# A change to a kernel

A Trainium2 kernel in raw Bass for eight cores. Each change is traced through the code before it is run; then its result is given, and at the end why.

## The inputs

From the reference program:

~~~python
kernel_name = 'mk_prb_d1_jaxref_1024_c130fe'
def setup_inputs(seed: int = 0):
    np.random.seed(seed)
    _w = jnp.asarray
    def _L0_attn_setup():
        import jax, jax.numpy as jnp
        import numpy as np
        import math
        DIM = 1024
        THETA = 10000.0
        def rope_cos_sin(seq_len, dim, dtype=jnp.float32):
            inv = 1.0 / THETA ** (jnp.arange(0, dim, 2, dtype=jnp.float32) / dim)
            t = jnp.arange(seq_len, dtype=jnp.float32)
            ang = jnp.outer(t, inv)
            return (jnp.cos(ang).astype(dtype), jnp.sin(ang).astype(dtype))
        def apply_rotary(x, cos, sin):
            B, S, D = x.shape
            xr = x[..., 0::2]
            xi = x[..., 1::2]
            or_ = xr * cos - xi * sin
            oi_ = xr * sin + xi * cos
            return jnp.stack([or_, oi_], axis=-1).reshape(B, S, D)
        key = jax.random.key(seed)
        ks = jax.random.split(key, 5)
        B, S, D = (4, 2048, DIM)
        x = jax.random.normal(ks[0], (B, S, D), dtype=jnp.float32)
        s = 1.0 / math.sqrt(D)
        wq = jax.random.normal(ks[1], (D, D), dtype=jnp.float32) * s
        wk = jax.random.normal(ks[2], (D, D), dtype=jnp.float32) * s
        wv = jax.random.normal(ks[3], (D, D), dtype=jnp.float32) * s
        wo = jax.random.normal(ks[4], (D, D), dtype=jnp.float32) * s
        return {'x': x, 'wq': wq, 'wk': wk, 'wv': wv, 'wo': wo}
    _L0_attn_in = _L0_attn_setup()
    def _L0_ffn_setup():
        import jax, jax.numpy as jnp
        import numpy as np
        HIDDEN = 1024
        N_ROUTED = 16
        N_SHARED = 2
        TOP_K = 2
        MID_R = HIDDEN // 4
        MID_S = HIDDEN // 2
        key = jax.random.key(seed)
        ks = jax.random.split(key, 8)
        s = 0.02
        return {'x': jax.random.normal(ks[0], (2, 1024, HIDDEN), dtype=jnp.float32), 'router_w': jax.random.normal(ks[1], (HIDDEN, N_ROUTED), dtype=jnp.float32) * s, 'wg_r': jax.random.normal(ks[2], (N_ROUTED, HIDDEN, MID_R), dtype=jnp.float32) * s, 'wu_r': jax.random.normal(ks[3], (N_ROUTED, HIDDEN, MID_R), dtype=jnp.float32) * s, 'wd_r': jax.random.normal(ks[4], (N_ROUTED, MID_R, HIDDEN), dtype=jnp.float32) * s, 'wg_s': jax.random.normal(ks[5], (N_SHARED, HIDDEN, MID_S), dtype=jnp.float32) * s, 'wu_s': jax.random.normal(ks[6], (N_SHARED, HIDDEN, MID_S), dtype=jnp.float32) * s, 'wd_s': jax.random.normal(ks[7], (N_SHARED, MID_S, HIDDEN), dtype=jnp.float32) * s}
    _L0_ffn_in = _L0_ffn_setup()
    _d = {
        "L0_attn_x": _L0_attn_in["x"],
        "L0_attn_wq": _L0_attn_in["wq"],
        "L0_attn_wk": _L0_attn_in["wk"],
        "L0_attn_wv": _L0_attn_in["wv"],
        "L0_attn_wo": _L0_attn_in["wo"],
        "L0_ffn_router_w": _L0_ffn_in["router_w"],
        "L0_ffn_wg_r": _L0_ffn_in["wg_r"],
        "L0_ffn_wu_r": _L0_ffn_in["wu_r"],
        "L0_ffn_wd_r": _L0_ffn_in["wd_r"],
        "L0_ffn_wg_s": _L0_ffn_in["wg_s"],
        "L0_ffn_wu_s": _L0_ffn_in["wu_s"],
        "L0_ffn_wd_s": _L0_ffn_in["wd_s"],
    }
    _x0 = _d["L0_attn_x"]
    _d["L0_attn_x"] = jax.random.normal(jax.random.fold_in(jax.random.key(seed), 1), (8, 4096, 1024), dtype=_x0.dtype)
    del _x0
    return _d
~~~

## The kernel

This version passes the check below. Parts that the changes do not touch are left out, as marked.

~~~python
import math
from contextlib import ExitStack
import numpy as np
import ml_dtypes
import concourse.bass as bass
import concourse.mybir as mybir
from concourse.bass_utils import run_bass_kernel_spmd
F32 = mybir.dt.float32
BF16 = mybir.dt.bfloat16
I32 = mybir.dt.int32
AF = mybir.ActivationFunctionType
ALU = mybir.AluOpType
AX = mybir.AxisListType
BFNP = ml_dtypes.bfloat16
S = 4096
D = 1024
NCH = 8
NE = 16
MID_R = 256
NTT = S // 512
NTOK = S // 128
NRT = 2 * S // 128 + NE - 1
SCALE = 1.0 / 32.0
EPS_LN = 1e-5
EPS_RT = 1e-9
C_ZERO, C_NHALF, C_DESC, C_ROW, C_K, C_T, C_TOK, C_P = 0, 1, 2, 18, 34, 66, 145, 177
NCST = 178
XV, REG, KEEP, END = 16512, 90240, 223360, 229344
class Chain:
    def __init__(self, eng, sem):
        self.eng, self.sem, self.n = eng, sem, 0
    def step(self, inst):
        inst.then_inc(self.sem, 1)
        self.n += 1
    def hold(self):
        self.eng.wait_ge(self.sem, self.n)
def first_plan():
    p = [("N", 0), ("N", 1), ("T", 0), ("N", 2), ("T", 1), ("N", 3), ("T", 2), ("N", 4), ("T", 3),
# ... lines 39 to 47 left out
    for tt in range(2, NTT):
        for m in range(NCH):
            g = 4 * (tt + 1) + m // 2
            if m % 2 == 1 and g + 1 < 4 * min(tt + 2 + m // 7, NTT):
                p.append(("N", g + 1))
            p.append(("GU", tt, m))
            if tt < NTT - 1 and m % 2 == 0:
                p.append(("T", g))
            if tt in (4, 5):
                p.append(("F", 8 * (tt - 4) + m))
            if tt == NTT - 1 and m < 6:
                p.append(("RT", m))
            if m % 2 == 1:
                p.append(("DN", tt - 1, m // 2))
            if tt < NTT - 1 and m % 2 == 1:
                p.append(("R", g))
    p += [("DN", NTT - 1, 0), ("RT", 6), ("DN", NTT - 1, 1), ("RT", 7), ("DN", NTT - 1, 2), ("DN", NTT - 1, 3)]
    return p
def build():
    nc = bass.Bass("TRN2", target_bir_lowering=False)
    root = ExitStack()
    def din(name, shape, dt):
        return nc.dram_tensor(name, shape, dt, kind="ExternalInput").ap()
    def dscr(name, shape, dt):
        return nc.dram_tensor(name, shape, dt).ap()
    x_d = din("x", [S, D], F32)
    wq_d = din("wq", [128, NCH * D], F32)
    wk_d = din("wk", [128, NCH * D], F32)
# ... lines 76 to 87 left out
    out_d = nc.dram_tensor("out", [S + 128, D], F32, kind="ExternalOutput").ap()
    xn_d = dscr("xn_rows", [S + 128, D], BF16)
    q_d = dscr("q_rows", [NTOK, 128, NCH * 128], BF16)
    slot_d = dscr("slots", [128 * NRT, 2], I32)
    def sem(stack, name):
        return stack.enter_context(nc.semaphore(name))
    def sems(stack, name, n):
        return [sem(stack, "%s%d" % (name, i)) for i in range(n)]
    slab = root.enter_context(nc.sbuf_tensor("slab", [128, END - XV], mybir.dt.uint8))
    class Area:
        def __init__(self, at, end):
            self.at, self.end = at, end
        def take(self, name, cols, dt):
            size = -(-cols * (2 if dt == BF16 else 4) // 32) * 32
            t = nc.alloc_sbuf_tensor_at(name, [128, cols], dt, offset=self.at)
            self.at += size
            assert self.at <= self.end, (name, self.at, self.end)
            return t
    keep = Area(KEEP, END)
    sqr = keep.take("squaresS", 3 * 128, BF16)
    ident, ltri, ones = sqr[:, 0:128], sqr[:, 128:256], sqr[:, 256:384]
    rw = keep.take("rwS", NCH * NE, BF16)
    cst = keep.take("cstS", NCST, F32)
# ... lines 111 to 114 left out
    lg_at = keep.at
    lg = keep.take("lgS", NTOK * NE, F32)
    small = keep.take("smallS", 64, F32)
    nc.const_aps.register(F32, 0.0, cst[:, C_ZERO:C_ZERO + 1])
    xv = nc.alloc_sbuf_tensor_at("xvS", [128, 9 * 4096], BF16, offset=XV)
    pall = root.enter_context(nc.psum_tensor("pall", [128, 4096], F32))
    def bank(b):
        return pall[:, b * 512:(b + 1) * 512]
    def bank16(b):
        return bank(b).bitcast(BF16)
    def xnt(tt, c):
        o = (tt + 1) * 4096 + c * 512
        return xv[:, o:o + 512]
    def run_block(tensor, vector, scalar, sync, gpsimd):
        with nc.Block() as block:
            block.tensor(tensor)
            block.vector(vector)
            block.scalar(scalar)
            block.sync(sync)
            block.gpsimd(gpsimd)
    wa_at, wb_at, wvo_at = REG + 65536, REG + 81920, REG + 98304
    stage_at, base_at = REG + 114688, REG + 126976
    def sb_at(name, cols, dt, at):
        return nc.alloc_sbuf_tensor_at(name, [128, cols], dt, offset=at)
# ... lines 139 to 141 left out
    def phase_s():
# ... lines 143 to 148 left out
        wo = sb_at("s_wo", NCH * D, BF16, wb_at)
        xs = [sb_at("s_x%d" % i, D, F32, (wvo_at if i < 4 else wb_at) + 4096 * (i % 4))
              for i in range(8)]
        xs += [sb_at("s_x%d" % (8 + i), D, F32, stage_at + 4096 * i) for i in range(3)]
        xr = [sb_at("s_xr%d" % i, D, BF16, wa_at + 2048 * i) for i in range(8)]
        xr += [sb_at("s_xr%d" % (8 + i), D, BF16, XV + 2048 * i) for i in range(2)]
        th = [sb_at("s_th%d" % i, 512, F32, XV + 4096 + 2048 * i) for i in range(2)]
        dst = [sb_at("s_dst%d" % i, 512, F32, base_at + 2048 * i) for i in range(3)]
        def xb(g):
            return g if g < 8 else 8 + g % 3
        def xrb(g):
            return g if g < 8 else 8 + g % 2
# ... lines 161 to 170 left out
        e16 = [rs.take("s_e%d" % i, 16, F32) for i in range(4)]
        s_c, s_c2 = sem(st, "s_cst"), sem(st, "s_rww")
        s_x, s_xst = sems(st, "s_xl", 11), sems(st, "s_xst", 10)
        s_w = sems(st, "s_wgu", NCH)
        s_wd, s_wv, s_wo, s_kq = sem(st, "s_wdl"), sem(st, "s_wvl"), sem(st, "s_wol"), sem(st, "s_kql")
        s_stat, s_pow, s_norm = sem(st, "s_stat"), sem(st, "s_pow"), sem(st, "s_norm")
        s_tp, s_tev = sem(st, "s_turn"), sem(st, "s_tev")
        s_b1, s_b1e = sem(st, "s_b1"), sem(st, "s_b1e")
        s_g, s_u, s_th, s_h = sem(st, "s_gate"), sem(st, "s_up"), sem(st, "s_tanh"), sem(st, "s_h")
        s_dn, s_dne, s_st = sem(st, "s_dn"), sem(st, "s_dne"), sems(st, "s_store", 3)
        s_own, s_pown = sem(st, "s_own"), sem(st, "s_pown")
        s_abf, s_rank, s_lm, s_ex = sem(st, "s_abf"), sem(st, "s_rank"), sem(st, "s_lm"), sem(st, "s_ex")
        s_pads, s_fill, s_zero = sem(st, "s_pads"), sem(st, "s_fill"), sem(st, "s_zero")
        plan = first_plan()
        gu_no = {p[1:]: i for i, p in enumerate([p for p in plan if p[0] == "GU"])}
        b1_no = {p: i for i, p in enumerate([p for p in plan if p[0] in "RF"])}
        NB1 = len(b1_no)
        def tensor(pe):
            pe.wait_ge(s_c, 32)
            for p in plan:
                if p[0] == "T":
# ... lines 192 to 196 left out
                    for c in range(NCH):
                        mm = pe.matmul(bank16(b)[:, c * 128:c * 128 + 128],
                                       xr[xrb(g)][:, c * 128:c * 128 + 128], ident,
                                       start=True, stop=True, is_transpose=True)
                    mm.then_inc(s_tp, 1)
                elif p[0] == "R":
# ... lines 203 to 226 left out
                elif p[0] == "GU":
# ... lines 228 to 234 left out
                    if q >= 2:
                        pe.wait_ge(s_h, q - 1)
                    for c in range(NCH):
                        mm = pe.matmul(bank(b), wg[:, m * 1024 + c * 128:m * 1024 + c * 128 + 128],
# ... lines 239 to 244 left out
                elif p[0] == "DN":
                    tt, j = p[1:]
                    if tt == 0 and j == 0:
                        pe.wait_ge(s_wd, 16 * NCH)
                    pe.wait_ge(s_h, gu_no[tt, 7] + 1)
                    for h in range(2):
                        d = 8 * tt + 2 * j + h
# ... lines 252 to 258 left out
                        mm.then_inc(s_dn, 1)
                elif p[0] == "RT" and p[1] == 3:
                    pe.wait_ge(s_abf, 1)
                    pe.wait_ge(s_b1e, NB1)
                    pe.matmul(bank(0), ltri, abf[:, :], start=True, stop=False)
                    for t in range(NTOK - 1):
                        n = NTOK - 1 - t
                        src = abf[:, t * NE:(t + 1) * NE].rearrange("p (o e) -> p o e", o=1)
                        pe.matmul(bank(0)[:, (t + 1) * NE:NTOK * NE].rearrange("p (t e) -> p t e", e=NE),
                                  ones, src.to_broadcast([128, n, NE]),
                                  start=False, stop=(t == NTOK - 2))
                    for t in range(NTOK):
                        mm = pe.matmul(bank(1)[:, 0:NE], ones, abf[:, t * NE:(t + 1) * NE],
                                       start=(t == 0), stop=(t == NTOK - 1))
                    mm.then_inc(s_rank, 1)
        def scalar(act):
            act.wait_ge(s_c, 32)
            act.activation(small[:, 60:61], cst[:, C_ZERO:C_ZERO + 1], AF.Tanh)
            for p in plan:
# ... lines 278 to 286 left out
                elif p[0] == "T":
# ... lines 288 to 290 left out
                    act.wait_ge(s_tp, g + 1)
                    act.copy(xv[:, o:o + 4096].rearrange("p (c t) -> p c t", c=NCH)[
                        :, :, (g % 4) * 128:(g % 4) * 128 + 128],
                        bank16(b).rearrange("p (c t) -> p c t", c=NCH)).then_inc(s_tev, 1)
                elif p[0] == "GU":
                    q = gu_no[p[1:]]
                    act.wait_ge(s_g, q + 1)
                    if q >= 2:
                        act.wait_ge(s_h, q - 1)
                    act.activation(th[q % 2][:, :], bank(2 + 2 * (q % 2)), AF.Tanh, scale=0.5
                                   ).then_inc(s_th, 1)
                elif p[0] == "DN":
                    for h in range(2):
                        d = 8 * p[1] + 2 * p[2] + h
                        act.wait_ge(s_dn, d + 1)
                        if d >= 3:
                            act.wait_ge(s_st[d % 3], 16 * (d // 3))
                        act.copy(dst[d % 3][:, :], bank(6 + h)).then_inc(s_dne, 1)
                elif p[0] == "RT" and p[1] == 3:
                    act.wait_ge(s_lm, 1)
                    act.activation(t1[:, :], t1[:, :], AF.Exp)
                    act.activation(v32[3][:, :], v32[3][:, :], AF.Exp).then_inc(s_ex, 1)
        def vector(dve):
            own = Chain(dve, s_own)
            def do(inst):
                own.step(inst)
                own.hold()
            def over_t(v):
                return v.rearrange("p (t o) -> p t o", o=1).to_broadcast([128, NTOK, NE])
            def over_e(v):
                return v.rearrange("p (o e) -> p o e", o=1).to_broadcast([128, NTOK, NE])
            def te(a):
                return a[:, :].rearrange("p (t e) -> p t e", e=NE)
            desc = cst[:, C_DESC:C_DESC + NE]
            tok1 = cst[:, C_TOK:C_TOK + NTOK]
            def best(src, one, m):
                do(dve.reduce_max(m, te(src), AX.X))
                do(dve.tensor_tensor(te(t1), te(src), over_t(m), ALU.is_ge))
                do(dve.tensor_tensor(te(t1), te(t1), over_e(desc), ALU.mult))
                do(dve.reduce_max(v32[2][:, :], te(t1), AX.X))
                do(dve.tensor_tensor(te(one), te(t1), over_t(v32[2][:, :]), ALU.is_equal))
            def route(k):
                own.hold()
                if k == 0:
                    dve.wait_ge(s_norm, NTOK)
                    dve.wait_ge(s_tp, NTOK)
                    dve.wait_ge(s_xst[8], 16 * 12)
                    dve.wait_ge(s_xst[9], 16 * 12)
# ... lines 339 to 409 left out
            for p in plan:
                if p[0] == "N":
                    g = p[1]
                    s, xx = stat[g % 3], xs[xb(g)]
                    dve.wait_ge(s_x[xb(g)], 16 * (1 if g < 8 else (g - 8) // 3 + 1))
                    if g >= 3:
                        dve.wait_ge(s_norm, g - 2)
# ... lines 417 to 433 left out
                elif p[0] == "GU":
                    tt, m = p[1:]
                    q = gu_no[p[1:]]
                    b = 2 + 2 * (q % 2)
                    dve.wait_ge(s_th, q + 1)
                    own.step(dve.scalar_tensor_tensor(th[q % 2][:, :], th[q % 2][:, :], 1.0, bank(b),
                                                      ALU.add, ALU.mult))
                    if tt >= 2 and m == 0:
                        dve.wait_ge(s_dn, 8 * (tt - 1))
                    dve.wait_ge(s_u, q + 1)
                    own.hold()
                    dve.scalar_tensor_tensor(hs[tt % 2][:, m * 512:m * 512 + 512], th[q % 2][:, :], 0.5,
                                             bank(b + 1), ALU.mult, ALU.mult).then_inc(s_h, 1)
                elif p[0] == "RT":
                    if p[1] == 0:
                        dve.wait_ge(s_b1e, NB1)
                    route(p[1])
        def gpsimd(gp):
            pn = 0
            def shared(m):
                gp.dma_start(wg[:, m * 1024:(m + 1) * 1024], wgs_d[m]).then_inc(s_w[m], 16)
                gp.dma_start(wu[:, m * 1024:(m + 1) * 1024], wus_d[m]).then_inc(s_w[m], 16)
            shared(0)
            gp.dma_start(rw[:, :], rw_d).then_inc(s_c2, 16)
            for p in plan:
# ... lines 459 to 471 left out
                elif p[0] == "GU":
                    tt, m = p[1:]
                    q = gu_no[p[1:]]
                    if tt == 0 and m + 4 < NCH:
                        if q:
                            gp.wait_ge(s_g, q)
                        shared(m + 4)
                    elif tt == 1 and m < 4:
                        gp.wait_ge(s_g, q)
                        for k in range(2 * m, 2 * m + 2):
# ... lines 482 to 502 left out
            gp.wait_ge(s_fill, 16)
        def sync(sp):
            def load(g):
                sp.dma_start(xs[xb(g)][:, :], x_d[g * 128:g * 128 + 128, :]).then_inc(s_x[xb(g)], 16)
            load(0)
            sp.dma_start(cst[:, :], cst_d).then_inc(s_c, 16)
            sp.dma_start(sqr[:, :], sq_d).then_inc(s_c, 16)
            for g in range(1, 8):
                load(g)
            for p in plan:
                if p[0] == "N":
                    g = p[1]
                    sp.wait_ge(s_norm, g + 1)
                    if 8 <= g + 3 < NTOK:
                        load(g + 3)
                    sp.dma_start(xn_d[g * 128:g * 128 + 128, :], xr[xrb(g)][:, :]
                                 ).then_inc(s_xst[xrb(g)], 16)
                elif p[0] == "DN":
                    tt, j = p[1:]
                    for h in range(2):
                        d = 8 * tt + 2 * j + h
                        sp.wait_ge(s_dne, d + 1)
                        r = tt * 512 + j * 128
                        sp.dma_start(out_d[r:r + 128, h * 512:h * 512 + 512], dst[d % 3][:, :]
                                     ).then_inc(s_st[d % 3], 16)
            for i in range(8):
                sp.wait_ge(s_xst[i], 16)
            for i in range(2):
                sp.wait_ge(s_xst[8 + i], 16 * 12)
            for i in range(3):
                sp.wait_ge(s_st[i], 16 * len([d for d in range(8 * NTT) if d % 3 == i]))
        run_block(tensor, vector, scalar, sync, gpsimd)
        st.close()
    kall = sb_at("kallS", NTT * 4096, BF16, REG)
    q_first = sb_at("q_first", NCH * 128, BF16, lg_at)
    s_q = sems(root, "ql", 2)
    def phase_p():
        st = ExitStack()
        tab = [sb_at("p_tab%d" % i, 1536, F32, stage_at + 6144 * i) for i in range(2)]
        rot = sb_at("p_rot", 1024, F32, base_at)
        qst = sb_at("p_qst", 1024, BF16, base_at + 4096)
        s_tab, s_qst = sems(st, "p_tab", 2), sem(st, "p_qst")
        s_pair, s_rope, s_v, s_ve = sem(st, "p_pair"), sem(st, "p_rope"), sem(st, "p_v"), sem(st, "p_ve")
        s_own, s_slot, s_back = sem(st, "p_own"), sem(st, "p_slot"), sem(st, "p_back")
        NI = NTT * 4
        pairs = ((0, 1), (2, 3), (6, 7))
# ... lines 549 to 570 left out
        def scalar(act):
            for i in range(NI):
                for h in range(2):
                    act.wait_ge(s_v, 2 * i + h + 1)
                    act.copy(xv[:, i * 1024 + h * 512:i * 1024 + h * 512 + 512], bank(4 + h)
                             ).then_inc(s_ve, 1)
        def vector(dve):
# ... lines 578 to 602 left out
        def gpsimd(gp):
            for n in range(64):
                gp.wait_ge(s_pair, 3 * n // 4 + 1)
                gp.indirect_dma_start(slot_d, bass.IndirectOffsetOnAxis(ap=sidx[:, n:n + 1], axis=0),
                                      rec[:, 2 * n:2 * n + 2], None).then_inc(s_slot, 16)
            gp.wait_ge(s_slot, 16 * 64)
            gp.dma_start(tabl[:, :], slot_d.rearrange("(p t) c -> p (t c)", t=NRT)).then_inc(s_back, 16)
            gp.wait_ge(s_back, 16)
        def sync(sp):
            def table(i):
                sp.dma_start(tab[i % 2][:, :], tab_d[i]).then_inc(s_tab[i % 2], 16)
            table(0)
            table(1)
            for i in range(NI):
                tt, c = i // 4, i % 4
                sp.wait_ge(s_rope, 2 * i + 2)
                if i + 2 < NI:
                    table(i + 2)
                for half in range(2):
                    col = (c + 4 * half) * 128
                    sp.dma_start(q_d[4 * tt:4 * tt + 4, :, col:col + 128].rearrange("t p q -> p t q"),
                                 qst[:, half * 512:half * 512 + 512].rearrange("p (t q) -> p t q", t=4)
                                 ).then_inc(s_qst, 16)
                if i == 3:
                    sp.wait_ge(s_qst, 32 * 4)
                    sp.dma_start(q_first[:, :], q_d[0]).then_inc(s_q[0], 16)
            sp.wait_ge(s_q[0], 16)
            sp.wait_ge(s_qst, 32 * NI)
        run_block(tensor, vector, scalar, sync, gpsimd)
        st.close()
    def phase_a():
        ar = Area(REG + 65536, KEEP)
        sc = ar.take("a_sc", S, F32)
        pr = ar.take("a_pr", S, BF16)
        qb = [q_first, ar.take("a_q1", NCH * 128, BF16)]
        ob = ar.take("a_o", D, F32)
        wgu = [ar.take("a_wgu%d" % i, 2 * NCH * MID_R, BF16) for i in range(2)]
        wdb = [ar.take("a_wd%d" % i, 2 * D, BF16) for i in range(2)]
        xg = [ar.take("a_xg%d" % i, D, BF16) for i in range(2)]
        xgt = ar.take("a_xgt", D, BF16)
        ta = ar.take("a_t", MID_R, F32)
        hh = ar.take("a_h", MID_R, BF16)
        ht = ar.take("a_ht", MID_R, BF16)
        ys = Area(XV + 8 * 8192, REG)
        yb = [ys.take("a_y%d" % i, D, F32) for i in range(2)]
        pt = [ar.take("a_pt%d" % i, 512, BF16) for i in range(3)]
        mx = small[:, 0:8]
        nmx = [small[:, 8 + i:9 + i] for i in range(2)]
        lp = [small[:, 12 + 4 * i:16 + 4 * i] for i in range(2)]
        rl = [small[:, 20 + i:21 + i] for i in range(2)]
        s_x, s_acc = sem(root, "a_xl"), sem(root, "a_acc")
        s_xg, s_wg, s_wd = sems(root, "a_xgl", 2), sems(root, "a_wgl", 2), sems(root, "a_wdl", 2)
        s_qk, s_se, s_mx, s_exp = sem(root, "a_qk"), sem(root, "a_se"), sem(root, "a_mx"), sem(root, "a_exp")
        s_t, s_te, s_av, s_oe, s_rl = sem(root, "a_t_"), sem(root, "a_te"), sem(root, "a_av"), sem(root, "a_oe"), sem(root, "a_rl")
        s_r1, s_r1e, s_r2, s_th, s_h = sem(root, "a_r1"), sem(root, "a_r1e"), sem(root, "a_r2"), sem(root, "a_th"), sem(root, "a_h_")
        s_r3, s_r3e, s_y, s_ye = sem(root, "a_r3"), sem(root, "a_r3e"), sem(root, "a_y_"), sem(root, "a_ye")
        s_own = sem(root, "a_own")
        B0 = 6
        NSTEP = 8 * NTOK + 9
        def stage(n):
            return ((n - B0) // 3, (n - B0) % 3) if n >= B0 else (-1, 0)
        def tensor(pe):
            def weigh(k):
                pe.wait_ge(s_te, k + 1)
                if k % 8 == 0 and k >= 8:
                    pe.wait_ge(s_oe, k // 8)
                for kc in range(4):
                    for h in range(2):
                        o = (4 * (k % 8) + kc) * 1024 + h * 512
                        mm = pe.matmul(bank(4 + h), pt[k % 3][:, kc * 128:kc * 128 + 128],
                                       xv[:, o:o + 512],
                                       start=(k % 8 == 0 and kc == 0), stop=(k % 8 == 7 and kc == 3))
                mm.then_inc(s_av, 1)
            def turn(k):
                pe.wait_ge(s_exp, 4 * (k // 8) + (k % 8) // 2 + 1)
                if k >= 2:
                    pe.wait_ge(s_te, k - 1)
                for kc in range(4):
                    o = (k % 8) * 512 + kc * 128
                    mm = pe.matmul(bank16(2 + k % 2)[:, kc * 128:kc * 128 + 128], pr[:, o:o + 128],
                                   ident, start=True, stop=True, is_transpose=True)
                mm.then_inc(s_t, 1)
            for n in range(NSTEP):
                i, s = n // 8, n % 8
                if i < NTOK:
                    if s == 0:
                        pe.wait_ge(s_q[i % 2], 16 * (i // 2 + 1))
                    if n >= 2:
                        pe.wait_ge(s_se, n - 1)
                    for c in range(NCH):
                        o = s * 4096 + c * 512
                        mm = pe.matmul(bank(n % 2), qb[i % 2][:, c * 128:c * 128 + 128],
                                       kall[:, o:o + 512], start=(c == 0), stop=(c == NCH - 1))
                    mm.then_inc(s_qk, 1)
                if n >= 9 and n < 8 * NTOK:
                    weigh(n - 9)
                if 8 <= n < 8 * NTOK + 8:
                    turn(n - 8)
                if n >= 8 * NTOK:
                    weigh(n - 9)
                t, what = stage(n)
                if what == 0 and 0 <= t <= NRT:
                    if t >= 1:
                        pe.wait_ge(s_r3e, t)
                        pe.wait_ge(s_wd[(t - 1) % 2], 16 * ((t - 1) // 2 + 1))
                        for m in range(2):
                            mm = pe.matmul(bank(7), ht[:, m * 128:m * 128 + 128],
                                           wdb[(t - 1) % 2][:, m * D:m * D + 512],
                                           start=(m == 0), stop=(m == 1))
                        mm.then_inc(s_y, 1)
                    if t < NRT:
                        pe.wait_ge(s_xg[t % 2], 16 * (t // 2 + 1))
                        for c in range(NCH):
                            mm = pe.matmul(bank16(6)[:, c * 128:c * 128 + 128],
                                           xg[t % 2][:, c * 128:c * 128 + 128], ident,
                                           start=True, stop=True, is_transpose=True)
                        mm.then_inc(s_r1, 1)
                elif what == 1 and 0 <= t <= NRT:
                    if t < NRT:
                        pe.wait_ge(s_wg[t % 2], 16 * (t // 2 + 1))
                        pe.wait_ge(s_r1e, t + 1)
                        if t >= 1:
                            pe.wait_ge(s_ye, 2 * t - 1)
                        for c in range(NCH):
                            mm = pe.matmul(bank(7), xgt[:, c * 128:c * 128 + 128],
                                           wgu[t % 2][:, c * 512:(c + 1) * 512],
                                           start=(c == 0), stop=(c == NCH - 1))
                        mm.then_inc(s_r2, 1)
                    if t >= 1:
                        if t < NRT:
                            pe.wait_ge(s_r1e, t + 1)
                        for m in range(2):
                            mm = pe.matmul(bank(6), ht[:, m * 128:m * 128 + 128],
                                           wdb[(t - 1) % 2][:, m * D + 512:m * D + 1024],
                                           start=(m == 0), stop=(m == 1))
                        mm.then_inc(s_y, 1)
                elif what == 2 and 0 <= t < NRT:
                    pe.wait_ge(s_h, t + 1)
                    if t >= 1:
                        pe.wait_ge(s_ye, 2 * t)
                    for m in range(2):
                        mm = pe.matmul(bank16(6)[:, m * 128:m * 128 + 128], hh[:, m * 128:m * 128 + 128],
                                       ident, start=True, stop=True, is_transpose=True)
                    mm.then_inc(s_r3, 1)
        def scalar(act):
            def expo(i, k):
                if k == 0:
                    act.wait_ge(s_mx, i + 1)
                    if i >= 2:
                        act.wait_ge(s_rl, i - 1)
                if i >= 1:
                    act.wait_ge(s_t, 8 * (i - 1) + 2 * k + 2)
                act.activation(pr[:, k * 1024:(k + 1) * 1024], sc[:, k * 1024:(k + 1) * 1024], AF.Exp,
                               bias=nmx[i % 2], accum_out=lp[i % 2][:, k:k + 1]).then_inc(s_exp, 1)
            for n in range(NSTEP):
                i, s = n // 8, n % 8
                t, what = stage(n)
                if s == 0 and 1 <= i <= NTOK:
                    expo(i - 1, 2)
                if s == 1 and 1 <= i <= NTOK:
                    expo(i - 1, 3)
                if what == 0 and 0 <= t <= NRT:
                    if t >= 1:
                        act.wait_ge(s_y, 2 * t - 1)
                        if t >= 3:
                            act.wait_ge(s_acc, 16 * y_done(t - 3))
                        act.copy(yb[(t - 1) % 2][:, 0:512], bank(7)).then_inc(s_ye, 1)
                    if t < NRT:
                        act.wait_ge(s_r1, t + 1)
                        if t >= 1:
                            act.wait_ge(s_r2, t)
                        act.copy(xgt[:, :], bank16(6)).then_inc(s_r1e, 1)
                elif what == 1 and 0 <= t <= NRT:
                    if t < NRT:
                        act.wait_ge(s_r2, t + 1)
                        if t >= 1:
                            act.wait_ge(s_h, t)
                        act.activation(ta[:, :], bank(7)[:, 0:MID_R], AF.Tanh, scale=0.5).then_inc(s_th, 1)
                    if t >= 1:
                        act.wait_ge(s_y, 2 * t)
                        act.copy(yb[(t - 1) % 2][:, 512:1024], bank(6)).then_inc(s_ye, 1)
                if s == 7 and i < NTOK:
                    expo(i, 0)
                    expo(i, 1)
        def vector(dve):
            own = Chain(dve, s_own)
            w_of = tabl[:, :].rearrange("p (t c) -> p t c", c=2)
            for n in range(NSTEP):
                i, s = n // 8, n % 8
                t, what = stage(n)
                if i < NTOK:
                    dve.wait_ge(s_qk, n + 1)
                    if i >= 1:
                        dve.wait_ge(s_exp, 4 * (i - 1) + s // 2 + 1)
                    dve.tensor_scalar(sc[:, s * 512:(s + 1) * 512], bank(n % 2), SCALE, None,
                                      ALU.mult, ALU.max, accum_out=mx[:, s:s + 1]).then_inc(s_se, 1)
                    if s == 7:
                        dve.wait_ge(s_se, n + 1)
                        if i >= 2:
                            dve.wait_ge(s_exp, 4 * (i - 1))
                        dve.reduce_max(nmx[i % 2], mx, AX.X, negate=True).then_inc(s_mx, 1)
                if s == 4 and 1 <= i <= NTOK:
                    dve.wait_ge(s_exp, 4 * i)
                    if i >= 3:
                        dve.wait_ge(s_oe, i - 2)
                    own.step(dve.reduce_sum(rl[(i - 1) % 2], lp[(i - 1) % 2], AX.X))
                    own.hold()
                    dve.reciprocal(rl[(i - 1) % 2], rl[(i - 1) % 2]).then_inc(s_rl, 1)
                if s == 0 and i >= 2:
                    a = i - 2
                    dve.wait_ge(s_av, 8 * a + 8)
                    dve.wait_ge(s_x, 16 * (a + 1))
                    dve.wait_ge(s_rl, a + 1)
                    dve.scalar_tensor_tensor(ob[:, :], pall[:, 4 * 512:6 * 512], rl[a % 2], ob[:, :],
                                             ALU.mult, ALU.add).then_inc(s_oe, 1)
                k = n - 8
                if 0 <= k < 8 * NTOK:
                    dve.wait_ge(s_t, k + 1)
                    if k >= 3:
                        dve.wait_ge(s_av, k - 2)
                    dve.tensor_copy(pt[k % 3][:, :], bank16(2 + k % 2)[:, 0:512]).then_inc(s_te, 1)
                if what == 1 and 0 <= t < NRT:
                    dve.wait_ge(s_th, t + 1)
                    own.step(dve.scalar_tensor_tensor(ta[:, :], ta[:, :], 1.0, bank(7)[:, 0:MID_R],
                                                      ALU.add, ALU.mult))
                    if t >= 1:
                        dve.wait_ge(s_r3, t)
                    own.hold()
                    dve.scalar_tensor_tensor(hh[:, :], ta[:, :], w_of[:, t, 1:2].bitcast(F32),
                                             bank(7)[:, MID_R:2 * MID_R], ALU.mult, ALU.mult
                                             ).then_inc(s_h, 1)
                elif what == 2 and 0 <= t < NRT:
                    dve.wait_ge(s_r3, t + 1)
                    if t >= 1:
                        dve.wait_ge(s_y, 2 * t)
                    dve.tensor_copy(ht[:, :], bank16(6)[:, 0:MID_R]).then_inc(s_r3e, 1)
        added = []
        for n in range(NSTEP):
            t, what = stage(n)
            if n % 8 == 0 and n >= 16:
                added.append(("O", n // 8 - 2))
            if what == 1 and 1 <= t <= NRT:
                added.append(("Y", t - 1))
        def y_done(t):
            return added.index(("Y", t)) + 1
        def o_done(i):
            return added.index(("O", i)) + 1
        def gpsimd(gp):
            row_of = tabl[:, :].rearrange("p (t c) -> p t c", c=2)
            def rows(t):
                gp.indirect_dma_start(xg[t % 2][:, :], None, xn_d,
                                      bass.IndirectOffsetOnAxis(ap=row_of[:, t, 0:1], axis=0)
                                      ).then_inc(s_xg[t % 2], 16)
            def gate_up(t):
                gp.indirect_dma_start(wgu[t % 2][:, :], None, wgu_d,
                                      bass.IndirectOffsetOnAxis(ap=widx[:, t:t + 1], axis=0),
                                      bounds_check=last_row, oob_is_err=False).then_inc(s_wg[t % 2], 16)
            def down(t):
                gp.indirect_dma_start(wdb[t % 2][:, :], None, wdr_d,
                                      bass.IndirectOffsetOnAxis(ap=widx[:, t:t + 1], axis=0),
                                      bounds_check=last_row, oob_is_err=False).then_inc(s_wd[t % 2], 16)
            last_row = gp.to_reg(NE * 128 - 1)
            rows(0)
            gate_up(0)
            rows(1)
            down(0)
            gate_up(1)
            for n in range(NSTEP):
                t, what = stage(n)
                if n % 8 == 0 and n >= 16:
                    i = n // 8 - 2
                    gp.wait_ge(s_oe, i + 1)
                    if o_done(i) > 1:
                        gp.wait_ge(s_acc, 16 * (o_done(i) - 1))
                    gp.dma_start(out_d[i * 128:i * 128 + 128, :], ob[:, :], accum_op=ALU.add
                                 ).then_inc(s_acc, 16)
                if what == 0 and 0 <= t and t + 2 < NRT:
                    gp.wait_ge(s_r1, t + 1)
                    rows(t + 2)
                if what == 1 and 0 <= t <= NRT:
                    if t + 2 < NRT:
                        gp.wait_ge(s_r2, t + 1)
                        gate_up(t + 2)
                    if t >= 1:
                        gp.wait_ge(s_ye, 2 * t)
                        if y_done(t - 1) > 1:
                            gp.wait_ge(s_acc, 16 * (y_done(t - 1) - 1))
                        gp.indirect_dma_start(
                            out_d, bass.IndirectOffsetOnAxis(ap=row_of[:, t - 1, 0:1], axis=0),
                            yb[(t - 1) % 2][:, :], None, compute_op=ALU.add).then_inc(s_acc, 16)
                    if t + 1 < NRT:
                        if t >= 1:
                            gp.wait_ge(s_y, 2 * t)
                        down(t + 1)
            gp.wait_ge(s_acc, 16 * len(added))
        def sync(sp):
            sp.dma_start(qb[1][:, :], q_d[1]).then_inc(s_q[1], 16)
            sp.dma_start(ob[:, :], x_d[0:128, :]).then_inc(s_x, 16)
            for i in range(NTOK):
                if i + 2 < NTOK:
                    sp.wait_ge(s_qk, 8 * (i + 1))
                    sp.dma_start(qb[i % 2][:, :], q_d[i + 2]).then_inc(s_q[i % 2], 16)
                if i >= 1:
                    sp.wait_ge(s_acc, 16 * o_done(i - 1))
                    sp.dma_start(ob[:, :], x_d[i * 128:i * 128 + 128, :]).then_inc(s_x, 16)
        run_block(tensor, vector, scalar, sync, gpsimd)
    phase_s()
    phase_p()
    phase_a()
    root.close()
    return nc
def chunk_major(w):
    C = w.shape[0] // 128
    return np.ascontiguousarray(
        w.reshape(C, 128, w.shape[1]).transpose(1, 0, 2).reshape(128, -1))
def prep_weights(wq, wk, wv, wo, rw, wgr, wur, wdr, wgs, wus, wds):
    f = np.float32
    order = np.concatenate([np.arange(0, D, 2), np.arange(1, D, 2)])
    wgr, wur, wdr = (np.asarray(a, f) for a in (wgr, wur, wdr))
    gu = np.concatenate([wgr.reshape(NE, NCH, 128, MID_R), wur.reshape(NE, NCH, 128, MID_R)], axis=3)
    wgs, wus, wds = (np.asarray(a, f) for a in (wgs, wus, wds))
    def pieces(w):
        a = w.reshape(2, NCH, 128, 4, 128).transpose(0, 3, 2, 1, 4)
        return np.ascontiguousarray(a.reshape(NCH, 128, NCH * 128))
    return {
        "wq": chunk_major(np.ascontiguousarray(np.asarray(wq, f)[order].T)),
        "wk": chunk_major(np.ascontiguousarray(np.asarray(wk, f)[order].T)),
        "wv": chunk_major(np.asarray(wv, f)),
        "wo": chunk_major(np.ascontiguousarray(np.asarray(wo, f).T)),
        "rw": chunk_major(np.asarray(rw, f)),
        "wgu": np.ascontiguousarray(gu.transpose(0, 2, 1, 3).reshape(NE * 128, 2 * NCH * MID_R)),
        "wdr": np.ascontiguousarray(
            wdr.reshape(NE, 2, 128, D).transpose(0, 2, 1, 3).reshape(NE * 128, 2 * D)),
        "wgs": pieces(wgs),
# ... lines 937 to 939 left out
def host_constants():
# ... lines 941 to 951 left out
    cst[:, C_T:C_T + NRT] = np.arange(NRT)
    cst[:, C_TOK:C_TOK + NTOK] = np.arange(NTOK) * 128 + np.arange(128)[:, None] + 1
    cst[:, C_P] = np.arange(128)
    return {"cst": cst, "zeros": np.zeros((128, D), np.float32), "squares": squares.astype(BFNP), "tab": np.ascontiguousarray(tab)}
_NC_CACHE = {}
def get_nc():
    if "nc" not in _NC_CACHE:
        _NC_CACHE["nc"] = build()
    return _NC_CACHE["nc"]
# ... lines 961 to 979 left out
~~~

## The check

Each version is built for the chip and then run in the instruction-level simulator with its race detector on. The run must end, and the outputs must be finite and agree with the reference within bounds. A version can fail by a data race, a semaphore race, a deadlock, NaN or inf, wrong values, a read of memory that it has not written, or a refusal by the build. The simulator fills memory that was never written with NaN and refuses most reads of bytes that still belong to an earlier tile.

## Change 1, to the kernel above

~~~diff
--- before.py
+++ after.py
@@ -639,13 +639,13 @@
         wgu = [ar.take("a_wgu%d" % i, 2 * NCH * MID_R, BF16) for i in range(2)]
         wdb = [ar.take("a_wd%d" % i, 2 * D, BF16) for i in range(2)]
         xg = [ar.take("a_xg%d" % i, D, BF16) for i in range(2)]
-        xgt = ar.take("a_xgt", D, BF16)
+        xgt = [ar.take("a_xgt%d" % i, D, BF16) for i in range(2)]
         ta = ar.take("a_t", MID_R, F32)
         hh = ar.take("a_h", MID_R, BF16)
         ht = ar.take("a_ht", MID_R, BF16)
         ys = Area(XV + 8 * 8192, REG)
         yb = [ys.take("a_y%d" % i, D, F32) for i in range(2)]
-        pt = [ar.take("a_pt%d" % i, 512, BF16) for i in range(3)]
+        pt = [ar.take("a_pt%d" % i, 512, BF16) for i in range(2)]
         mx = small[:, 0:8]
         nmx = [small[:, 8 + i:9 + i] for i in range(2)]
         lp = [small[:, 12 + 4 * i:16 + 4 * i] for i in range(2)]
@@ -654,7 +654,8 @@
         s_xg, s_wg, s_wd = sems(root, "a_xgl", 2), sems(root, "a_wgl", 2), sems(root, "a_wdl", 2)
         s_qk, s_se, s_mx, s_exp = sem(root, "a_qk"), sem(root, "a_se"), sem(root, "a_mx"), sem(root, "a_exp")
         s_t, s_te, s_av, s_oe, s_rl = sem(root, "a_t_"), sem(root, "a_te"), sem(root, "a_av"), sem(root, "a_oe"), sem(root, "a_rl")
-        s_r1, s_r1e, s_r2, s_th, s_h = sem(root, "a_r1"), sem(root, "a_r1e"), sem(root, "a_r2"), sem(root, "a_th"), sem(root, "a_h_")
+        s_xt = sems(root, "a_xt", 2)
+        s_r2, s_th, s_h = sem(root, "a_r2"), sem(root, "a_th"), sem(root, "a_h_")
         s_r3, s_r3e, s_y, s_ye = sem(root, "a_r3"), sem(root, "a_r3e"), sem(root, "a_y_"), sem(root, "a_ye")
         s_own = sem(root, "a_own")
         B0 = 6
@@ -669,7 +670,7 @@
                 for kc in range(4):
                     for h in range(2):
                         o = (4 * (k % 8) + kc) * 1024 + h * 512
-                        mm = pe.matmul(bank(4 + h), pt[k % 3][:, kc * 128:kc * 128 + 128],
+                        mm = pe.matmul(bank(4 + h), pt[k % 2][:, kc * 128:kc * 128 + 128],
                                        xv[:, o:o + 512],
                                        start=(k % 8 == 0 and kc == 0), stop=(k % 8 == 7 and kc == 3))
                 mm.then_inc(s_av, 1)
@@ -710,27 +711,18 @@
                                            wdb[(t - 1) % 2][:, m * D:m * D + 512],
                                            start=(m == 0), stop=(m == 1))
                         mm.then_inc(s_y, 1)
-                    if t < NRT:
-                        pe.wait_ge(s_xg[t % 2], 16 * (t // 2 + 1))
-                        for c in range(NCH):
-                            mm = pe.matmul(bank16(6)[:, c * 128:c * 128 + 128],
-                                           xg[t % 2][:, c * 128:c * 128 + 128], ident,
-                                           start=True, stop=True, is_transpose=True)
-                        mm.then_inc(s_r1, 1)
                 elif what == 1 and 0 <= t <= NRT:
                     if t < NRT:
                         pe.wait_ge(s_wg[t % 2], 16 * (t // 2 + 1))
-                        pe.wait_ge(s_r1e, t + 1)
+                        pe.wait_ge(s_xt[t % 2], 16 * (t // 2 + 1))
                         if t >= 1:
                             pe.wait_ge(s_ye, 2 * t - 1)
                         for c in range(NCH):
-                            mm = pe.matmul(bank(7), xgt[:, c * 128:c * 128 + 128],
+                            mm = pe.matmul(bank(7), xgt[t % 2][:, c * 128:c * 128 + 128],
                                            wgu[t % 2][:, c * 512:(c + 1) * 512],
                                            start=(c == 0), stop=(c == NCH - 1))
                         mm.then_inc(s_r2, 1)
                     if t >= 1:
-                        if t < NRT:
-                            pe.wait_ge(s_r1e, t + 1)
                         for m in range(2):
                             mm = pe.matmul(bank(6), ht[:, m * 128:m * 128 + 128],
                                            wdb[(t - 1) % 2][:, m * D + 512:m * D + 1024],
@@ -767,11 +759,6 @@
                         if t >= 3:
                             act.wait_ge(s_acc, 16 * y_done(t - 3))
                         act.copy(yb[(t - 1) % 2][:, 0:512], bank(7)).then_inc(s_ye, 1)
-                    if t < NRT:
-                        act.wait_ge(s_r1, t + 1)
-                        if t >= 1:
-                            act.wait_ge(s_r2, t)
-                        act.copy(xgt[:, :], bank16(6)).then_inc(s_r1e, 1)
                 elif what == 1 and 0 <= t <= NRT:
                     if t < NRT:
                         act.wait_ge(s_r2, t + 1)
@@ -818,9 +805,9 @@
                 k = n - 8
                 if 0 <= k < 8 * NTOK:
                     dve.wait_ge(s_t, k + 1)
-                    if k >= 3:
-                        dve.wait_ge(s_av, k - 2)
-                    dve.tensor_copy(pt[k % 3][:, :], bank16(2 + k % 2)[:, 0:512]).then_inc(s_te, 1)
+                    if k >= 2:
+                        dve.wait_ge(s_av, k - 1)
+                    dve.tensor_copy(pt[k % 2][:, :], bank16(2 + k % 2)[:, 0:512]).then_inc(s_te, 1)
                 if what == 1 and 0 <= t < NRT:
                     dve.wait_ge(s_th, t + 1)
                     own.step(dve.scalar_tensor_tensor(ta[:, :], ta[:, :], 1.0, bank(7)[:, 0:MID_R],
@@ -877,7 +864,7 @@
                     gp.dma_start(out_d[i * 128:i * 128 + 128, :], ob[:, :], accum_op=ALU.add
                                  ).then_inc(s_acc, 16)
                 if what == 0 and 0 <= t and t + 2 < NRT:
-                    gp.wait_ge(s_r1, t + 1)
+                    gp.wait_ge(s_xt[t % 2], 16 * (t // 2 + 1))
                     rows(t + 2)
                 if what == 1 and 0 <= t <= NRT:
                     if t + 2 < NRT:
@@ -896,15 +883,27 @@
                         down(t + 1)
             gp.wait_ge(s_acc, 16 * len(added))
         def sync(sp):
+            def turned(t):
+                sp.wait_ge(s_xg[t % 2], 16 * (t // 2 + 1))
+                if t >= 2:
+                    sp.wait_ge(s_r2, t - 1)
+                sp.dma_start_transpose(xgt[t % 2][:, :].rearrange("p (c r) -> p c r", c=NCH), xg[t % 2][:, :]
+                                       ).then_inc(s_xt[t % 2], 16)
             sp.dma_start(qb[1][:, :], q_d[1]).then_inc(s_q[1], 16)
             sp.dma_start(ob[:, :], x_d[0:128, :]).then_inc(s_x, 16)
-            for i in range(NTOK):
-                if i + 2 < NTOK:
+            for t in range(2):
+                turned(t)
+            for n in range(NSTEP):
+                i = n // 8
+                t, what = stage(n)
+                if n % 8 == 7 and i + 2 < NTOK:
                     sp.wait_ge(s_qk, 8 * (i + 1))
                     sp.dma_start(qb[i % 2][:, :], q_d[i + 2]).then_inc(s_q[i % 2], 16)
-                if i >= 1:
-                    sp.wait_ge(s_acc, 16 * o_done(i - 1))
-                    sp.dma_start(ob[:, :], x_d[i * 128:i * 128 + 128, :]).then_inc(s_x, 16)
+                if n % 8 == 1 and 3 <= i < NTOK + 2:
+                    sp.wait_ge(s_acc, 16 * o_done(i - 3))
+                    sp.dma_start(ob[:, :], x_d[(i - 2) * 128:(i - 1) * 128, :]).then_inc(s_x, 16)
+                if what == 1 and 0 <= t and t + 2 < NRT:
+                    turned(t + 2)
         run_block(tensor, vector, scalar, sync, gpsimd)
     phase_s()
     phase_p()
~~~

### Trace

1. The hunks in order.
   - Buffers: `xgt` becomes two [128,1024] BF16 tiles, and `pt` goes from three tiles to two.
   - Semaphores: `s_r1` and `s_r1e` go; `s_xt` (two) comes.
   - `weigh`: reads `pt[k % 2]`.
   - PE, what 0: the eight transposes into bank 6 go. PE, what 1: waits `s_xt[t % 2]` and reads `xgt[t % 2]`; the bank 6 half loses its `s_r1e` wait.
   - ACT: the copy bank 6 to `xgt` goes, with its waits on `s_r1` and `s_r2`.
   - DVE: `pt[k % 2]`, with wait `s_av >= k - 1` from k = 2.
   - GpSimd: `rows(t + 2)` waits `s_xt` in place of `s_r1`.
   - SP: `turned(t)` does a DMA transpose; the loop over i becomes a loop over n in `range(NSTEP)`, holding q loads, `ob` loads and transposes.

2. Space. `ar` runs from REG+65536 = 155776 to 223360, which is 67584 bytes. The sum is sc 16384, pr 8192, q1 2048, ob 4096, wgu 16384, wdb 8192, xg 4096, xgt 4096, ta 1024, hh 512, ht 512 = 65536. Two `pt` tiles add 2048, giving 67584. `take` asserts `self.at <= self.end`, so equality fits. The semaphore count is unchanged: two out, two in.

3. Can `pt[k % 2]` be overwritten while PE still reads it? `weigh(k)` raises `s_av` to k+1. The copy for k = 2 waits `s_av >= 1`, so `weigh(0)` has finished; k = 100 waits 99, so `weigh(98)` has; k = 255 waits 254, so `weigh(253)` has. Each is the previous user of that slot. For progress, copy k sits at n = k+8 and `weigh(k-2)` at n = k+7, needing only copy k-2. At the tail, `turn(255)` comes at n = 263 and `weigh(254)` after it, still satisfied. The two-slot ring holds.

4. Does the removed evacuation leave bank 6 unordered? Its users are now the second half of y and the transpose of `hh`. At stage t, what 0, PE waits `s_r3e >= t`, so DVE has read the `hh` transpose of t-1 before the what 1 matmul writes bank 6. At what 2 PE waits `s_ye >= 2 * t`, so ACT has copied bank 6 out. For t = 0 there is no earlier user in this phase. At t = 79 (NRT = 64 + 15) the `s_r3e >= 79` wait stands before both y halves. The dropped `s_r1e` waits guarded only the transpose that is gone.

5. Is bank 7 still guarded? Gate/up for t waits `s_ye >= 2 * t - 1`, the ACT copy of the first y half. That y half follows `s_r3e >= t`, and DVE raises that after reading bank 7 for `hh`. The tanh waits `s_r2 >= t + 1`, and `s_h >= t` covers `ta`. Nothing lost its order here.

6. Is the transpose operand legal, and who writes `xgt` first? It is issued from SP, 2-byte, 128 partitions, SBUF destination; the Trainium skill's DMA page asks for HWDGE, 2-byte dtype, a partition count in multiples of 16 and an SBUF destination. The tiles start at multiples of 32 bytes. The destination [128, 8, 128] matches the per-chunk layout `xgt[:, c*128:...]` that PE uses. All transposes come from the SP queue, so there is one transposing stream, and no remote writes are printed in this phase. The exact shape rule of `dma_start_transpose` is the builder's, and the verdict does not rest on it.

7. Are `xg`, `xgt` and `s_xt` ordered? `turned(0)` and `turned(1)` wait `s_xg[0] >= 16` and `s_xg[1] >= 16`, filled by `rows(0)` and `rows(1)` ahead of the GpSimd loop. `turned(2)` waits `s_xg[0] >= 32` and `s_r2 >= 1`, so PE has finished with `xgt[0]`. `rows(2)` waits `s_xt[0] >= 16`, so transpose 0 has read `xg[0]`. A middle trip, t = 40: `s_xg[0] >= 336`, `s_r2 >= 39`. The last, t = 78: `s_xg[0] >= 640`, `s_r2 >= 77`. Two increments never overlap on one `s_xt`: transpose t+2 needs `rows(t + 2)`, which waits transpose t.

8. Does SP's new order hold up the early trips? At n = 7, SP waits `s_qk >= 8`, loads q 2, then waits for `turned(2)`. At n = 25, i = 3, it waits `s_acc` for O 0 and loads x 1. DVE needs x 1 at its own n = 24. The SP waits before that load are `s_qk >= 24` (PE step 23) and `turned(7)` (PE step 22, `rows(7)` at GpSimd step 21); none depends on DVE's O 1. When a what 1 falls on n = 8i, the gate/up matmul follows `turn` and `weigh` of the same step, which need DVE only up to n - 1. So a middle trip makes progress.

9. Are all `ob` loads issued? DVE uses block a at `s == 0 and i >= 2`, with a = i - 2 and `dve.wait_ge(s_x, 16 * (a + 1))`. NTOK = 32 and NSTEP = 8*32 + 9 = 265, so n ends at 264 = 8*33, giving i = 33, a = 31 and a wait for 512. GpSimd likewise handles O 31 at n = 264. SP issues the load of block i - 2 when `n % 8 == 1 and 3 <= i < NTOK + 2`. The bound admits i = 33, but that needs n = 8*33 + 1 = 265, outside `range(NSTEP)`. The last one reached is n = 257, i = 32, which loads x rows 3840 to 3967 (block 30).

10. Count. The load before the loop gives 16. The loop gives i = 3 to 32, thirty loads, 480. `s_x` ends at 496. No other printed line increments phase_a's `s_x`. The old loop issued 1 + 31 loads, 512. So DVE at n = 264 waits for 512 for ever, GpSimd then waits for `s_oe >= 32` and never finishes, and the block cannot end.

11. Weighing. Buffers, banks and the transpose handshake close by the waits of steps 3 to 8. The missing last `ob` load is certain on every schedule, with no dependence on data. It strikes at the very end of phase_a, but no earlier fault was found. The forecast is a hang in which DVE waits on `s_x` at 496 of 512.

Verdict before the run: it deadlocks (chance of passing: 2 in 100).

### Result

The version deadlocked.

~~~text
DeadlockException: Deadlock detected!
simulate(): machine quiescent with 5 timeline(s) still parked — deadlock:
  Core 0: DVE is stuck at I-17794 (EventSemaphore, just before kernel.py:803): a_xl (Sem172) is 496 and must be >= 512. Everything found on this core that adds to it has run; SP I-19100 (DMACopy, kernel.py:904) is the last in program order.
  Core 0: PL is stuck at I-20060 (EventSemaphore, just before kernel.py:864): a_oe (Sem187) is 31 and must be >= 32. DVE I-17796 (TensorScalarPtr, kernel.py:803) would add 1, but comes 2 instructions after I-17794, where DVE is stuck.
  Core 0: ACT is stuck at I-20070 (EventSemaphore, just after kernel.py:747): barrier_Pool_Activation_PE_DVE_SP_release (Sem97) is 0 and must be >= 1. PL I-20079 (EventSemaphore) would add 4, but comes 7 instructions after I-20060, where PL is stuck.
  Core 0: SP is stuck at I-20076 (EventSemaphore, just after kernel.py:904): barrier_Pool_Activation_PE_DVE_SP_release (Sem97) is 0 and must be >= 1. PL I-20079 (EventSemaphore) would add 4, but comes 7 instructions after I-20060, where PL is stuck.
  Core 0: PE is stuck at I-20072 (EventSemaphore, just after kernel.py:673): barrier_Pool_Activation_PE_DVE_SP_release (Sem97) is 0 and must be >= 1. PL I-20079 (EventSemaphore) would add 4, but comes 7 instructions after I-20060, where PL is stuck.
~~~

## Trying a fix

Steps 9 and 10 found this fault. DVE holds `a_xl` at 496 of 512, and SP I-19100 is its last increment. PL lacks the 32nd `a_oe`; the other engines wait at the barrier. A repair must issue load 31.

~~~diff
--- before.py
+++ after.py
@@ -900,5 +900,5 @@
                     sp.wait_ge(s_qk, 8 * (i + 1))
                     sp.dma_start(qb[i % 2][:, :], q_d[i + 2]).then_inc(s_q[i % 2], 16)
-                if n % 8 == 1 and 3 <= i < NTOK + 2:
+                if n % 8 == 0 and 3 <= i < NTOK + 2:
                     sp.wait_ge(s_acc, 16 * o_done(i - 3))
                     sp.dma_start(ob[:, :], x_d[(i - 2) * 128:(i - 1) * 128, :]).then_inc(s_x, 16)
~~~

Loads now fall at n = 24 to 264: 31 of them, plus the first, bring `s_x` to 512. Each still waits for the accumulate of the previous block, issued eight steps earlier, and precedes any `turned` of its own step, so no new cycle arises. No space or semaphore is added. The remaining risk is a fault the hang hid, chiefly the element order of the DMA transpose or a race report. Chance of passing: 85 in 100.

The patched version passed the check.

The run confirms that the patched version passes the check; it was not run on a chip. The patch cures the fault: the trip i = 33 now falls at n = 264, inside `range(NSTEP)`, and every load in the loop still waits for the previous block's accumulate. It gives up no part of the change. By the code, a final load of block 31 after the loop, behind `o_done(30)`, would also serve; that was not run.

## Why change 1 failed

The rule is that a wait for at least a count needs increments that add up to at least that count; it comes from the code and the message. Before the change, the SP loop over `range(NTOK)` protected these lines: together with the load ahead of it, it issued one `ob` load per block whatever NSTEP was. A chip would hang too: no instruction exists that supplies the last 16.

The trace in hindsight. The forecast was right. Steps 9 and 10 decided it, and the patched version, which moves only the step of the load, passes. Recounted against the code, the other numbers hold: the 67584 bytes, the `pt` ring waits, t = 79 as the drain stage, and the `s_xg` and `s_r2` values. One clause is too strong: step 3 says that `weigh(k-2)` needs only copy k-2, but where k-2 is a multiple of 8 from 8 on, `weigh` also waits for `s_oe`. DVE raises that count at its own n = k+6, before copy k, so the step's conclusion stands. Step 6 left the builder's shape rule for `dma_start_transpose` open; the first run settles that the build took it, and the pass of the patched version shows that the outputs agree with the reference through it. Step 8's claim that the early trips progress is borne out, because DVE reached n = 264. The trace named no second fault, and the runs showed none.

To carry over. When a loop over items is recast as a loop over pipeline steps, work out the step at which the last item's load falls and compare it with the range's end, then compare the total of increments with the consumer's last wait.
